# A change to a kernel

A Trainium2 kernel in raw Bass. Each change is traced through the code before it is run; then its result is given, and at the end why.

## The inputs

The reference program's inputs, by name, type and shape:

~~~text
x: float32 [12500, 128]
src: int32 [212500]
dst: int32 [212500]
edge_type_8: int32 [212500]
L0_gnn_w1: float32 [8, 128, 128]
L0_gnn_sl1: float32 [128, 128]
L0_gnn_b1: float32 [128]
L0_gnn_w2: float32 [8, 128, 128]
L0_gnn_sl2: float32 [128, 128]
L0_gnn_b2: float32 [128]
L1_gnn_W1: float32 [128, 128]
L1_gnn_b1: float32 [128]
L1_gnn_W2: float32 [128, 128]
L1_gnn_b2: float32 [128]
~~~

## The kernel

This version passes the check below. Parts that the changes do not touch are left out, as marked.

~~~python
import concourse.bass as bass
from concourse import mybir
from contextlib import ExitStack
F32 = mybir.dt.float32
I32 = mybir.dt.int32
BF16 = mybir.dt.bfloat16
U8 = mybir.dt.uint8
ALU = mybir.AluOpType
ACT = mybir.ActivationFunctionType
AX = mybir.AxisListType
P = 128
D = 128
N = 12500
E = 212500
NREL = 8
EPS = 1e-5
KG = 7
GN = 64
TN = 16
TK = TN * NREL
RING = 8
PAIR = 2
PR = RING // PAIR
PT = PAIR * KG
BUFS = 2
UN = RING * KG
TB = 119
NTB = 14
NT = TB * NTB
NG = NT // KG
IT = NG // RING
TILES = -(-E // P)
class Part:
    def __init__(self, at, tiles):
        self.at, self.tiles, self.groups = at, tiles, len(tiles)
        self.pairs = range(at, at + len(tiles) // PAIR)
    def of(self, h):
        return self.tiles[h - self.at * PAIR]
FULL = Part(0, [KG] * RING)
LEFT = Part(0, [min(KG, TILES - g * KG) for g in range(IT * RING, NG)])
LEFT_PARTS = [Part(0, LEFT.tiles[:PAIR]), Part(1, LEFT.tiles[PAIR:])]
ENDS = len(LEFT.pairs)
NGP = NG // PAIR
OFFS = 16
assert NT % KG == 0 and min(LEFT.tiles) > 0 and NG % PAIR == 0 and RING % PAIR == 0 and PR % BUFS == 0
assert LEFT.groups % PAIR == 0 and BUFS < ENDS < PR and PAIR == BUFS and PT <= OFFS
CH = 512
CB = CH // P
NCH = -(-N // CH)
LASTN = N - (NCH - 1) * CH
LASTB = -(-LASTN // P)
NB = (NCH - 1) * CB + LASTB
NPAD = NB * P
assert LASTB == 2
ACC = NPAD + GN
NODE_BITS = 5
NODES = 1 << NODE_BITS
COLS = GN // NODES + 1
SPOTS = COLS * NODES
DEG_COLS = NPAD // NODES
assert CH % NODES == 0 and NPAD % NODES == 0
DEG_PARTS = 4
DEG_ROWS = DEG_COLS // DEG_PARTS
assert DEG_COLS % DEG_PARTS == 0 and DEG_ROWS <= P
OWN = (UN - 2, UN - 1)
BY_SYNC, BY_ACT = range(2)
LIST = 16
LISTS = P // LIST
# ... lines 69 to 74 stand in the diff
TURN = PR - 1
assert LEFT_PARTS[1].at + len(LEFT_PARTS[1].pairs) == TURN and max(EARLY) <= PT + KG
class Chain:
    def __init__(self, eng, sem, base):
        self.eng, self.sem, self.base, self.n = eng, sem, base, 0
    def then(self, ins):
        ins.then_inc(self.sem, 1)
        self.n += 1
        self.eng.wait_ge(self.sem, self.base + self.n)
def gate(eng, passed):
    eng.sem_inc(passed, 1)
def bc_last(ap, n):
    return ap.unsqueeze(len(ap.shape)).broadcast_to([*ap.shape, n])
def build(nc, x, src, dst, rel, w1, sl1, b1, w2, sl2, b2, gw1, gb1, gw2, gb2, out):
    with ExitStack() as top:
        def sb(name, shape, dt=F32):
            return top.enter_context(nc.sbuf_tensor(name, shape, dt))
        def scratch(name, *shape):
            return nc.dram_tensor(name, shape, F32, kind="Internal").ap()
        x1_d, part_d, h_d = (scratch(n, NPAD, D) for n in ("x1_d", "part_d", "h_d"))
        dinv_d = scratch("dinv_d", NPAD)
        own_d = nc.dram_tensor("own_d", (IT + 1, len(OWN), P), I32, kind="Internal").ap()
        c = Shared()
        c.W = [sb("w1s", [P, NREL, D]), sb("w2s", [P, NREL, D])]
        c.SL = [sb("sl1s", [P, D]), sb("sl2s", [P, D])]
        c.B = [sb("b1s", [P, 1]), sb("b2s", [P, 1])]
        c.GW = [sb("gw1s", [P, D]), sb("gw2s", [P, D])]
        c.GB = [sb("gb1s", [P, 1]), sb("gb2s", [P, D])]
        c.ident = sb("ident", [P, P])
        c.zeros_bf = sb("zeros_bf", [P, P], BF16)
        c.zeros = c.zeros_bf[:, 0:1].broadcast_to([P, CH])
        c.one_bf = sb("one_bf", [P, 1], BF16)
        c.eps = sb("eps", [P, 1])
        c.src_i = sb("src_i", [P, NT + UN], I32)
        c.rows = sb("rows", [P, UN, D])
        c.idx = sb("idx", [P, UN], I32)
        c.node = sb("node", [P, NT])
        c.relf = sb("relf", [P, NT])
        c.lo_b = sb("lo_b", [P, NT])
        c.glo = sb("glo", [P, NG])
        c.key = sb("key", [P, NT])
        c.gs = sb("gs", [P, NG])
        c.off_i = sb("off_i", [1, NGP, OFFS], I32)
        c.gs_i = sb("gs_i", [1, NG], I32)
        c.gs8 = sb("gs8", [1, NG])
        c.list_i = [sb(f"list_i{o}", [1, P], I32) for o in range(len(OWN))]
        c.step_t, c.step_g, c.carry = sb("step_t", [P, 1]), sb("step_g", [P, 1]), sb("carry", [P, 1])
        c.found = sb("found", [NODES, DEG_COLS + COLS])
        c.deg = sb("deg", [DEG_ROWS, DEG_PARTS, NODES])
        c.dinv = sb("dinv", [P, NB])
        c.acc = sb("acc", [P, ACC])
        c.rounds_i = sb("rounds_i", [1, 2], I32)
        c.ends_i = sb("ends_i", [1, 1 + NCH], I32)
        c.top, c.own_d = top, own_d
        c.passed = top.enter_context(nc.semaphore("passed"))
        c.over = top.enter_context(nc.semaphore("over"))
        c.psum = [top.enter_context(nc.psum_tensor(f"bank{i}", [P, CH], F32)) for i in range(8)]
        c.iota = c.psum[IOTA_BANK][:, 0:TK]
        loads = [(c.W[0], w1.rearrange("r i o -> i r o")), (c.W[1], w2.rearrange("r i o -> i r o")),
                 (c.SL[0], sl1), (c.SL[1], sl2), (c.GW[0], gw1), (c.GW[1], gw2),
                 (c.B[0], b1.rearrange("(p a) -> p a", a=1)), (c.B[1], b2.rearrange("(p a) -> p a", a=1)),
                 (c.GB[0], gb1.rearrange("(p a) -> p a", a=1)), (c.GB[1], gb2.partition_broadcast(P))]
        c.early = early = Early(nc, top, c)
        last = Gathers(nc, top, c, "r3", h_d, 1, 2, 1, None)
        second = Gathers(nc, top, c, "r2", x1_d, 0, 1, PAIR, last)
        first = Gathers(nc, top, c, "r1", x, 0, 0, PAIR, second)
        with ExitStack() as ctx:
            prologue = Prologue(nc, ctx, c, early, Blocks(nc, ctx), (dst, src, rel), loads)
            tail = Tail1(nc, ctx, c, x, x1_d)
            one = relational_sum(nc, ctx, c, "r1", first, c.W[0], tail, prologue, None)
        with ExitStack() as ctx:
            tail = Tail2(nc, ctx, c, x, x1_d, part_d, h_d, dinv_d)
            two = relational_sum(nc, ctx, c, "r2", second, c.W[1], tail, None, early)
        with ExitStack() as ctx:
            tail = Tail3(nc, ctx, c, part_d, out)
# ... lines 150 to 187 left out
class Early:
    BATCH = CB
    def __init__(self, nc, top, c):
        def sb(name, shape, dt=F32):
            return top.enter_context(nc.sbuf_tensor(f"e_{name}", shape, dt))
# ... lines 193 to 195 left out
        self.chunk_in, self.spread, self.hot, self.found, self.fixed = (
            top.enter_context(nc.semaphore(f"e_{n}")) for n in ("chunk_in", "spread", "hot", "found", "fixed"))
# ... lines 198 to 213 left out
        batches, before = self.of(g)
# ... lines 215 to 236 left out
    def dve(self, dve, g):
        batches, before = self.of(g)
# ... lines 239 to 249 left out
        for b, tiles in enumerate(batches):
            dve.wait_ge(self.found, before + b + 1)
            for j, t in enumerate(tiles):
                if t % KG == 0 or j == 0:
                    dve.wait_ge(g.landed[t // KG], KG * 16)
# ... lines 255 to 261 left out
        batches, before = self.of(g)
# ... lines 263 to 265 left out
class Prologue:
    def __init__(self, nc, ctx, c, early, blocks, edges, loads):
        def sb(name, shape, dt=F32):
            return ctx.enter_context(nc.sbuf_tensor(f"p_{name}", shape, dt))
        def sem(name):
            return c.top.enter_context(nc.semaphore(f"p_{name}"))
        self.nc, self.c, self.early, self.blocks, self.edges, self.loads = nc, c, early, blocks, edges, loads
        w = NTB * P
        part = [c.acc[0:TB, i * w:(i + 1) * w] for i in range(6)]
# ... lines 275 to 278 left out
        self.own_i = sb("own_i", [IT, len(OWN), P], I32)
# ... lines 280 to 283 left out
        self.ilo, self.done, self.ends = sb("ilo", [P, IT]), sb("done", [P, IT]), sb("ends", [P, 1])
        self.iota_sb = sb("iota_sb", [P, TK])
        self.count, self.above = sb("count", [P, IT]), sb("above", [P, 1])
# ... lines 287 to 299 left out
        before = (NTB - 1) * TB
        of, r, done = self.edges[a], self.raw[a], self.raw_in[a]
# ... lines 302 to 307 left out
    def sync(self, sync):
# ... lines 309 to 313 left out
        sync.dma_start(self.own_i[:, :, :], self.edges[self.SRC][0:IT * UN * P].rearrange("(i u e) -> i u e", u=UN, e=P)[:, OWN[0]:UN, :]
                       ).then_inc(self.own_moved, 16)
        for to, of in self.loads:
            sync.dma_start(to[:], of).then_inc(self.weights_in, 16)
        sync.wait_ge(self.dve_cast, 3)
        sync.dma_start(self.c.own_d[0:IT], self.own_i[:, :, :]).then_inc(self.own_moved, 16)
        sync.dma_start(self.c.own_d[IT:IT + 1], self.own_i[0:1, :, :]).then_inc(self.own_moved, 16)
        sync.wait_ge(self.own_moved, 48)
        sync.wait_ge(self.ready, 1)
    def pool(self, pool):
# ... lines 324 to 328 left out
        pool.iota(self.count[:, :], [[1, IT]], base=1, channel_multiplier=0,
# ... lines 330 to 338 left out
    def pe(self, pe, idx_ready):
# ... lines 340 to 380 left out
        pe.transpose(c.psum[7][0:1, 0:P], self.ends[:, 0:1], c.ident[:, :]).then_inc(self.turned, 1)
# ... lines 382 to 405 left out
    def dve(self, dve, t, g):
# ... lines 407 to 437 left out
        ch.then(dve.tensor_reduce(self.ilo[:, :], c.glo[:, 0:IT * RING].rearrange("p (i h) -> p i h", h=RING), AX.X,
# ... lines 439 to 442 left out
        dve.tensor_reduce(self.ends[:, :], self.done[:, :], AX.X, ALU.max).then_inc(self.tiles, 1)
# ... lines 444 to 464 left out
        ch.then(dve.tensor_scalar(spi[:, 1:2], spi[:, 0:1], GN.bit_length() - 1, None, ALU.arith_shift_right))
# ... lines 466 to 473 left out
        for at, part in enumerate(LEFT_PARTS):
            first = IT * RING + part.at * PAIR
            ch.then(dve.tensor_reduce(sp[:, 6 + at:7 + at], c.glo[0:1, first:first + part.groups], AX.X, ALU.min))
# ... lines 477 to 484 left out
        dve.sem_inc(self.ready, 1)
# ... lines 486 to 490 left out
    gsb = bc_last(gs[:, :], KG)
    ch.then(dve.scalar_tensor_tensor(by_group(t2), gsb, float(GN - TN), by_group(start), ALU.add, ALU.min))
    ch.then(dve.tensor_scalar(c.gs8[:, :], gs[0:1, :], float(NREL), None, ALU.mult))
    by_pair = lambda ap: ap.rearrange("o (p j) -> o p j", j=PAIR)
    ch.then(dve.scalar_tensor_tensor(
        c.off_i[:, :, 0:PT].rearrange("o p (j k) -> o p j k", k=KG),
        t2[0:1, :].rearrange("o (p j k) -> o p j k", j=PAIR, k=KG), float(NREL),
        bc_last(by_pair(c.gs8[:, :]), KG), ALU.mult, ALU.subtract))
    ch.then(dve.tensor_scalar(c.gs_i[:, :], gs[0:1, :], float(NPAD), None, ALU.min))
    ch.then(dve.tensor_tensor(t2[:, :], c.node[:, :], t2[:, :], ALU.subtract))
def node_blocks(dve, c, ch, gs, b):
    ch.then(dve.tensor_copy(b.gs_low[:, :], gs[:, :]))
    ch.then(dve.tensor_scalar(b.gs_low[:, :], b.gs_low[:, :], NODES - 1, None, ALU.bitwise_and))
    ch.then(dve.tensor_copy(b.gs_block[:, :], b.gs_low[:, :]))
    ch.then(dve.tensor_tensor(b.gs_block[:, :], gs[:, :], b.gs_block[:, :], ALU.subtract))
    ch.then(dve.tensor_scalar(b.gb_i[:, :], b.gs_block[0:1, :], 1.0 / NODES, float(DEG_COLS), ALU.mult, ALU.min))
    ch.then(dve.tensor_tensor(by_group(b.spot), by_group(c.node), bc_last(b.gs_block[:, :], KG), ALU.subtract))
def windows(dve, c, ch, t, blocks):
    t1, t2 = t
    n = ch.n
    ch.then(dve.tensor_scalar(c.gs[:, :], c.glo[:, :], c.step_g[:, 0:1], None, ALU.add))
    if blocks:
        spot = blocks.spot
        node_blocks(dve, c, ch, c.gs, blocks)
        ch.then(dve.tensor_tensor(by_group(t1), by_group(c.node), bc_last(c.gs[:, :], KG), ALU.subtract))
        ch.then(dve.tensor_scalar(t2[:, :], t1[:, :], 0.0, None, ALU.is_ge))
        ch.then(dve.scalar_tensor_tensor(t2[:, :], t1[:, :], float(GN), t2[:, :], ALU.is_lt, ALU.mult))
        ch.then(dve.scalar_tensor_tensor(spot[:, :], spot[:, :], 1.0, t2[:, :], ALU.add, ALU.mult))
        ch.then(dve.tensor_scalar(c.carry[:, :], c.step_t[:, :], FAR, -1.0, ALU.mult, ALU.add))
        ch.then(dve.tensor_scalar(spot[:, :], spot[:, :], c.carry[:, 0:1], None, ALU.add))
    ch.then(dve.tensor_tensor(by_group(t1), by_group(c.lo_b), bc_last(c.gs[:, :], KG), ALU.max))
    ch.then(dve.tensor_scalar(t1[:, :], t1[:, :], c.step_t[:, 0:1], None, ALU.add))
    window_columns(dve, c, ch, c.gs, t1, t2)
    ch.then(dve.tensor_tensor(t1[:, :], c.node[:, :], t1[:, :], ALU.is_ge))
    ch.then(dve.scalar_tensor_tensor(t2[:, :], t2[:, :], float(NREL), c.relf[:, :], ALU.mult, ALU.add))
    ch.then(dve.scalar_tensor_tensor(t2[:, :], t2[:, :], 1.0, t1[:, :], ALU.add, ALU.mult))
    ch.then(dve.tensor_scalar(c.key[:, :], t2[:, :], -1.0, None, ALU.add))
    ch.then(dve.tensor_scalar(c.step_t[:, :], c.step_t[:, :], float(TN), None, ALU.add))
    ch.then(dve.tensor_scalar(c.carry[:, :], c.step_t[:, :], float(GN), float(GN), ALU.is_ge, ALU.mult))
    ch.then(dve.tensor_tensor(c.step_t[:, :], c.step_t[:, :], c.carry[:, :], ALU.subtract))
    ch.then(dve.tensor_tensor(c.step_g[:, :], c.step_g[:, :], c.carry[:, :], ALU.add))
    assert ch.n - n == window_steps(blocks)
def window_steps(blocks):
    return 28 if blocks else 16
FAR = 1048576.0
class Chunk:
    def __init__(self, q, k, m, s=0, b=CB):
        self.k, self.m, self.s, self.b, self.n = k, m, s, b, b * P
        self.last = s == 1
        self.i = q if self.last else q * (NCH - 1) + k
        self.free = m + 1 - s
        self.cols = bass.ds(k * CH, self.n)
        self.blocks = bass.ds(k * CB, b)
def last_two(q):
    m = q * NCH + (NCH - 2)
    return [Chunk(q, NCH - 2, m), Chunk(q, NCH - 1, m + 1, 1, LASTB)]
def passes_to(eng, c, k, iteration):
    since = eng.value_load(c.ends_i[0:1, bass.ds(k, 1)], min_val=0, max_val=IT)
    until = eng.value_load(c.ends_i[0:1, bass.ds(k + 1, 1)], min_val=0, max_val=IT)
    with eng.If(since < until):
        with eng.Fori(since, until) as i:
            iteration(i, FULL)
    eng.end_ifs()
def by_chunk(eng, c, q, iteration, early, late):
    def reach(k):
        passes_to(eng, c, k, iteration)
    early(eng, [Chunk(q, 0, q * NCH)])
    with eng.Fori(0, NCH - 2) as k:
        m = eng.snap(q * NCH + k)
        reach(k)
        late(eng, [Chunk(q, k, m)], [Chunk(q, k + 1, m + 1)])
    two = last_two(q)
    early(eng, two[1:])
    reach(NCH - 2)
    reach(NCH - 1)
# ... lines 566 to 571 stand in the diff
    tiles = part.of(h)
    return (tiles + 1) // 2 if part is not FULL and h >= (ENDS - 1) * PAIR else tiles
class Gathers:
    def __init__(self, nc, top, c, tag, table, which, turns, incs, then):
        def sem(name):
            return top.enter_context(nc.semaphore(f"{tag}_{name}"))
        self.c, self.table, self.which, self.incs = c, table, which, incs
        self.most = N // GN + 2 if which else 4 * (N // GN + 1) + 1
        self.turns, self.then = turns, then
        self.landed = [sem(f"landed{h}") for h in range(RING + PAIR)]
        assert [s.num - self.landed[0].num for s in self.landed] == list(range(RING + PAIR))
        self.own = [[sem(f"own{o}_{b}") for b in range(OWN_SEMS)] for o in range(len(OWN))]
        assert [s.num - self.landed[-1].num for own in self.own for s in own] == list(range(1, len(OWN) * OWN_SEMS + 1))
        self.list_in = [sem(f"list_in{o}") for o in range(len(OWN))]
        self.cleared = sem("cleared")
        self.idx_ready = sem("idx_ready")
        self.summed = sem("summed")
    def place(self, s):
        p, t = divmod(s, PT)
        return (p + self.turns * TURN) % PR * PT + t
    def start(self, pe):
        pe.sem_inc(self.summed, self.incs * PR)
    def pairs_summed(self, q, i, p):
        return q * (self.incs * NGP) + (i * (self.incs * PR) + self.incs * (p + 1))
    def cols(self, p):
        return self.c.idx[:, p * PT:(p + 1) * PT]
    def hand_over(self, act, rounds):
        act.wait_ge(self.idx_ready, rounds * ((IT + 1) * PR) + PR)
        act.sem_inc(self.then.idx_ready, PR)
    def begin(self, eng):
        if self.turns:
            eng.wait_ge(self.c.over, self.turns)
            gate(eng, self.c.passed)
    def take(self, act, p, q, i):
        act.wait_ge(self.idx_ready, (q * (IT + 1) + i - 1) * PR + p + 1)
        act.wait_ge(self.summed, self.pairs_summed(q, i, p))
        act.copy(self.cols(p), self.c.src_i[:, bass.ds(i * UN + p * PT, PT)]).then_inc(self.idx_ready, 1)
    def again(self, act, q):
        act.wait_ge(self.summed, q * (self.incs * NGP) + self.incs * (NGP + PR))
        for p in range(PR):
            self.take(act, p, q + 1, 0)
    def early(self, pool, rounds, stored):
        then, tiles = self.then, EARLY[self.then.turns]
        last, free = TURN, IT
        if tiles > PT:
            last, free = 0, IT + 1
        pool.wait_ge(self.summed, rounds * (self.incs * NGP) + self.incs * (free * PR + last + 1 - NGP))
        pool.wait_ge(stored, rounds * NCH)
        gate(pool, self.c.passed)
        for t in range(tiles):
            pool.indirect_dma_start(
                out=self.c.rows[:, then.place(t), :], out_offset=None, in_=then.table[0:HEAD, :],
# ... lines 624 to 630 stand in the diff
                pool.wait_ge(self.idx_ready, (q * (IT + 1) + i) * PR + p + 1)
                gate(pool, self.c.passed)
# ... lines 633 to 648 stand in the diff
        for own in self.own[BY_ACT]:
            pool.sem_inc(own, 1)
        one_round(0, EARLY[self.turns])
        if ready is not None:
            pool.wait_ge(ready, 1)
            gate(pool, self.c.passed)
        rounds = rounds_of(pool, self.c, self.which, self.most)
        with pool.If(rounds > 1):
            with pool.Fori(1, rounds) as q:
                pool.wait_ge(self.summed, q * (self.incs * NGP) + self.incs * PR)
                gate(pool, self.c.passed)
                landed = range(self.landed[0].num, self.landed[0].num + len(self.landed))
                pool.dma_reset(landed)
                pool.sem_clear(range(self.landed[0].num, self.own[-1][-1].num + 1))
                pool.sem_inc(self.cleared, 1)
                for own in self.own[BY_ACT]:
                    pool.sem_inc(own, 1)
                one_round(q)
        pool.end_ifs()
        if self.then is not None:
            self.early(pool, rounds, stored)
    def fetch_list(self, eng, o, i):
        eng.dma_start(self.c.list_i[o][0:1, :], self.c.own_d[bass.ds(i, 1), o, :]).then_inc(self.list_in[o], 16)
    def own_free(self, eng, o, q, i):
        eng.wait_ge(self.summed, self.pairs_summed(q, i, OWN[o] // PT))
        self.list_there(eng, o, q, i)
        gate(eng, self.c.passed)
    def list_there(self, eng, o, q, i):
        eng.wait_ge(self.list_in[o], q * (IT * 16) + i * 16 + 16 * (1 - o))
    def load_own(self, nc, eng, o, lists):
        c = self.c
        to, table = c.rows[:, self.place(OWN[o]), :].bitcast(U8), self.table.bitcast(U8).rearrange("n b -> (n b)")
        for first in [n * LIST for n in lists]:
            _, starts = nc.values_load_multi_w_load_instructions(
                c.list_i[o][0:1, first:first + LIST], engines=bass.OrderedEngineSet([eng.engine]),
                min_val=0, max_val=(N - 1) * ROW, skip_runtime_bounds_check_because="nodes of the graph")
            for row, start in enumerate(starts, first):
                eng.dma_start(to[row:row + 1, :], table[bass.ds(start, ROW)].unsqueeze(0)
                              ).then_inc(self.own[o][row // (P // OWN_SEMS)], 16)
    def wait_rows(self, pe, part, h, i, k):
        tiles, half = part.of(h), halves(part, h)
        assert OWN == (UN - 2, UN - 1)
# ... lines 691 to 697 stand in the diff
                for own in self.own[by]:
                    pe.wait_ge(own, i * rows + rows)
            elif by == BY_ACT:
                for own in self.own[by]:
                    pe.wait_ge(own, i * rows + 1)
        elif k == 0:
            pe.wait_ge(self.landed[h], (i * KG + half) * 16)
        elif k == half:
            pe.wait_ge(self.landed[RING + h % PAIR], (tiles - half) * 16)
def relational_sum(nc, ctx, c, tag, g, W, tail, prologue, early):
    def sb(name, shape, dt=F32):
        return ctx.enter_context(nc.sbuf_tensor(f"{tag}_{name}", shape, dt))
    def sem(name):
        return c.top.enter_context(nc.semaphore(f"{tag}_{name}"))
    most, summed = g.most, g.summed
    S = sb("S", [P, BUFS, PT, TK])
    agg = sb("agg", [P, RING, GN, NREL])
    t = [S[:, :, :, :].rearrange("p b k n -> p (b k n)")[:, 0:NT],
           agg[:, :, :, :].rearrange("p h n r -> p (h n r)")[:, 0:NT]]
    counts = prologue is not None
    hot = sb("hot", [P, BUFS, PT, SPOTS], BF16) if counts else None
    placed = sb("placed", [P, BUFS, PAIR, SPOTS], BF16) if counts else None
    hot_ready = sem("hot_ready")
    agg_out = sem("agg_out")
    mixed = sem("mixed")
    added = sem("added")
    counted = sem("counted")
    tallied = sem("tallied")
    steps, table_steps = sem("steps"), sem("table_steps")
    zeroed, zeros = prologue.zeroed if prologue else sem("zeroed"), 2
    agg_ps, mix_ps, cnt_ps = c.psum[0:2], c.psum[2], c.psum[5][0:NODES, 0:PAIR * COLS]
    NIT = IT + ENDS
    blocks = prologue and prologue.blocks
    def sync(sync):
        g.begin(sync)
        if prologue:
            prologue.sync(sync)
        else:
            early.sync(sync, g)
        tail.start_sync(sync)
        rows_and_chunks(nc, sync, c, g, tail, rounds_of(sync, c, 0, most))
        sync.sem_inc(c.over, 1)
    def scalar(act):
        g.begin(act)
        if prologue:
            prologue.act(act)
        tail.start_act(act)
        if early:
            early.zero(act, g, zeroed)
        rounds = rounds_of(act, c, 0, most)
        with act.Fori(0, rounds) as q:
            def iteration(i, part):
                if part is FULL:
                    indices_and_own(nc, act, g, q, i)
            by_chunk(act, c, q, iteration, tail.act_early, tail.act_late)
            g.list_there(act, BY_ACT, q, IT)
            g.again(act, q)
        tail.end_act(act, rounds)
        g.hand_over(act, rounds)
    def gpsimd(pool):
        if prologue:
            prologue.pool(pool)
        g.run(pool, prologue and prologue.ready, tail.stored)
    def tensor(pe):
        g.begin(pe)
        g.start(pe)
        pe.sem_inc(mixed, 1)
        tail.start_pe(pe)
        if prologue:
            prologue.pe(pe, g.idx_ready)
        else:
            early.pe(pe, g)
        rounds = rounds_of(pe, c, 0, most)
        with pe.Fori(0, rounds) as q:
            pe.wait_ge(hot_ready, q * NGP + 1)
            pe.wait_ge(g.cleared, q + 1)
            gate(pe, c.passed)
            def iteration(i, part):
                n = pe.snap(q * NG + i * RING)
                np = pe.snap(q * NGP + i * PR)
                def mix(at, h0, groups):
                    pe.wait_ge(agg_out, n + (h0 + groups + BUFS))
                    pe.wait_ge(added, q * NIT + i + (at + 1))
                    for r in range(NREL):
                        mm = pe.matmul(mix_ps[:, 0:groups * GN], W[:, r, :], agg[:, h0:h0 + groups, :, r],
                                       start=(r == 0), stop=(r == NREL - 1))
                    mm.then_inc(mixed, 1)
                for p in part.pairs:
                    pb = p % BUFS
                    _, offs = nc.values_load_multi_w_load_instructions(
                        c.off_i[0:1, bass.ds(i * PR + p, 1), :], engines=bass.OrderedEngineSet([pe.engine]),
                        min_val=0, max_val=(GN - TN) * NREL, skip_runtime_bounds_check_because="clamped on the chip")
                    for j in range(PAIR):
                        h = p * PAIR + j
                        pe.wait_ge(agg_out, n + (h + 1))
                        pe.matmul(agg_ps[j][:, :], c.zeros_bf[:, :], c.zeros, start=True, stop=False,
                                  skip_group_check=True)
                        if j == 0:
                            pe.wait_ge(hot_ready, np + (p + 1))
                            if counts:
                                pe.wait_ge(tallied, np + (p + 1))
                                for of in range(PAIR):
                                    for b in range(COLS):
                                        at = of * COLS + b
                                        mm = pe.matmul(cnt_ps[:, at:at + 1],
                                                       placed[:, pb, of, b * NODES:(b + 1) * NODES], c.one_bf[:, :],
                                                       start=True, stop=True)
                                mm.then_inc(counted, 1)
                        tiles = part.of(h)
                        for k in range(tiles):
                            g.wait_rows(pe, part, h, i, k)
                            mm = pe.matmul(agg_ps[j][:, bass.ds(offs[j * KG + k], TK)], c.rows[:, g.place(h * KG + k), :],
                                           S[:, pb, j * KG + k, :], start=False, stop=(k == tiles - 1),
                                           skip_group_check=True)
                        mm.then_inc(summed, 1)
                    if part is not FULL:
                        mix(p, p * PAIR, PAIR)
                if part is FULL:
                    mix(0, 0, RING)
            by_chunk(pe, c, q, iteration, tail.pe_early, tail.pe_late)
    def vector(dve):
        g.begin(dve)
        dve.sem_inc(added, 1)
        dve.sem_inc(agg_out, BUFS)
        dve.sem_inc(tallied, 1)
# ... lines 823 to 828 left out
        with dve.If(rounds > 1):
# ... lines 830 to 833 left out
        dve.end_ifs()
        def one_hot(p, q, i, ch):
            b = p % BUFS
            at = bass.ds(i * UN + p * PT, PT)
            dve.wait_ge(summed, g.pairs_summed(q, i, p - BUFS + PR))
            if counts:
                ch.then(dve.tensor_tensor(hot[:, b, :, :], spots.unsqueeze(1).broadcast_to([P, PT, SPOTS]),
                                          bc_last(blocks.spot[:, at], SPOTS), ALU.is_equal))
                with nc.allow_low_precision("counts of at most KG"):
                    dve.tensor_reduce(placed[:, b, :, :], hot[:, b, :, :].rearrange("p (j k) n -> p j n k", k=KG), AX.X,
                                      ALU.add)
            dve.tensor_tensor(S[:, b, :, :], c.iota[:, :].unsqueeze(1).broadcast_to([P, PT, TK]),
                              bc_last(c.key[:, at], TK), ALU.is_equal).then_inc(hot_ready, 1)
        spots = c.iota[:, 0:SPOTS]
        first_steps = BUFS if counts else 0
        def ahead(part, p):
            return part is FULL or p + BUFS < ENDS
        def part_steps(part):
            adds = part.groups - 1 if part is FULL else len(part.pairs) * (PAIR - 1)
            return (len(part.pairs) + sum(ahead(part, p) for p in part.pairs) if counts else 0) + adds
        left_steps = [part_steps(part) for part in LEFT_PARTS]
        round_steps = first_steps + IT * part_steps(FULL) + sum(left_steps)
        with dve.Fori(0, rounds) as q:
            with dve.If(rounds > 1):
                windows(dve, c, Chain(dve, table_steps, q * window_steps(blocks) + 2), t, blocks)
                gate(dve, c.passed)
            dve.end_ifs()
            ch = Chain(dve, steps, q * round_steps)
            for p in range(BUFS):
                one_hot(p, q, 0, ch)
            dve.wait_ge(zeroed, zeros)
            gate(dve, c.passed)
            def iteration(i, part):
                np = dve.snap(q * NGP + i * PR)
                before = left_steps[0] if part is LEFT_PARTS[1] else 0
                ch = Chain(dve, steps, q * round_steps + (i * part_steps(FULL) + (first_steps + before)))
                def load(table, most):
                    _, values = nc.values_load_multi_w_load_instructions(
                        table[0:1, bass.ds(i * RING + part.at * PAIR, part.groups)],
                        engines=bass.OrderedEngineSet([dve.engine]),
                        min_val=0, max_val=most, skip_runtime_bounds_check_because="clamped on the chip")
                    return values
                def add(at, starts):
                    dve.wait_ge(mixed, q * NIT + i + (at + 2))
                    for j, start in enumerate(starts):
                        window = c.acc[:, bass.ds(start, GN)]
                        ins = dve.tensor_tensor(window, window, mix_ps[:, j * GN:(j + 1) * GN], ALU.add)
                        if j < len(starts) - 1:
                            ch.then(ins)
                    ins.then_inc(added, 1)
                    dve.wait_ge(added, q * NIT + i + (at + 2))
                blocks_at = load(blocks.gb_i, DEG_COLS) if counts else None
                starts = load(c.gs_i, NPAD) if part is not FULL else None
                n = dve.snap(q * NG + i * RING)
                dve.wait_ge(mixed, q * NIT + i + 1)
                for p in part.pairs:
                    first = (p - part.at) * PAIR
                    for h in range(p * PAIR, (p + 1) * PAIR):
                        dve.wait_ge(summed, n + (h + 1 + RING))
                        dve.tensor_copy(agg[:, h, :, :], agg_ps[h % BUFS][:, :].rearrange("p (n r) -> p n r", r=NREL)
                                        ).then_inc(agg_out, 1)
                    if counts:
                        dve.wait_ge(counted, np + (p + 1))
                        for j in range(PAIR):
                            window = c.found[:, bass.ds(blocks_at[first + j], COLS)]
                            ins = dve.tensor_tensor(window, window, cnt_ps[:, j * COLS:(j + 1) * COLS], ALU.add)
                            if j < PAIR - 1:
                                ch.then(ins)
                        ins.then_inc(tallied, 1)
                    if ahead(part, p):
                        one_hot((p + BUFS) % PR, q, i + (p + BUFS) // PR, ch)
                    if part is not FULL:
                        add(p, starts[first:first + PAIR])
                if part is FULL:
                    add(0, load(c.gs_i, NPAD))
                gate(dve, c.passed)
                assert ch.n == part_steps(part)
            by_chunk(dve, c, q, iteration, tail.dve_early, tail.dve_late)
# ... lines 912 to 931 stand in the diff
def plain_sum(nc, ctx, c, g, tail, early):
    tag = "r3"
    def sb(name, shape, dt=F32):
        return ctx.enter_context(nc.sbuf_tensor(f"{tag}_{name}", shape, dt))
    def sem(name):
        return c.top.enter_context(nc.semaphore(f"{tag}_{name}"))
    most, summed = g.most, g.summed
    S = sb("S", [P, BUFS, PT, GN])
    hot_ready = sem("hot_ready")
    added = sem("added")
    steps, table_steps, zeroed = sem("steps"), sem("table_steps"), sem("zeroed")
    sum_ps = c.psum[0:2]
    def sync(sync):
        g.begin(sync)
        early.sync(sync, g)
        tail.start_sync(sync)
        rows_and_chunks(nc, sync, c, g, tail, rounds_of(sync, c, 1, most))
    def scalar(act):
        g.begin(act)
        early.zero(act, g, zeroed)
        rounds = rounds_of(act, c, 1, most)
        with act.Fori(0, rounds) as q:
            def iteration(i, part):
                if part is FULL:
                    indices_and_own(nc, act, g, q, i)
            by_chunk(act, c, q, iteration, tail.act_early, tail.act_late)
            g.list_there(act, BY_ACT, q, IT)
            g.again(act, q)
        tail.end_act(act, rounds)
    def gpsimd(pool):
        g.run(pool, None, None)
    def tensor(pe):
        g.begin(pe)
        g.start(pe)
        early.pe(pe, g)
        rounds = rounds_of(pe, c, 1, most)
        with pe.Fori(0, rounds) as q:
            pe.wait_ge(g.cleared, q + 1)
            gate(pe, c.passed)
            def iteration(i, part):
                np = pe.snap(q * NGP + i * PR)
                for p in part.pairs:
                    b = p % BUFS
                    pe.wait_ge(added, np + (p + 1))
                    pe.wait_ge(hot_ready, np + (p + 1))
                    for j in range(PAIR):
                        h = p * PAIR + j
                        tiles = part.of(h)
                        for k in range(tiles):
                            g.wait_rows(pe, part, h, i, k)
                            mm = pe.matmul(sum_ps[b][:, j * GN:(j + 1) * GN], c.rows[:, g.place(h * KG + k), :],
                                           S[:, b, j * KG + k, :], start=(k == 0), stop=(k == tiles - 1))
                    mm.then_inc(summed, 1)
            by_chunk(pe, c, q, iteration, tail.pe_early, tail.pe_late)
    def vector(dve):
        g.begin(dve)
        dve.sem_inc(added, BUFS)
        tail.start_dve(dve)
        early.dve(dve, g)
        dve.memset(c.step_g[:, :], 0.0).then_inc(table_steps, 1)
        dve.wait_ge(table_steps, 1)
        rounds = rounds_of(dve, c, 1, most)
        def one_hot(p, q, i):
            dve.wait_ge(summed, g.pairs_summed(q, i, p - BUFS + PR))
            dve.tensor_tensor(
                S[:, p % BUFS, :, :], c.iota[:, 0:GN].unsqueeze(1).broadcast_to([P, PT, GN]),
                bc_last(c.key[:, bass.ds(i * UN + p * PT, PT)], GN), ALU.is_equal).then_inc(hot_ready, 1)
        per_table = 4
        with dve.Fori(0, rounds) as q:
            ch = Chain(dve, table_steps, q * per_table + 1)
            ch.then(dve.tensor_scalar(c.gs[:, :], c.glo[:, :], c.step_g[:, 0:1], None, ALU.add))
            ch.then(dve.tensor_scalar(c.gs_i[:, :], c.gs[0:1, :], float(NPAD), None, ALU.min))
            ch.then(dve.tensor_tensor(by_group(c.key), by_group(c.node), bc_last(c.gs[:, :], KG), ALU.subtract))
            ch.then(dve.tensor_scalar(c.step_g[:, :], c.step_g[:, :], float(GN), None, ALU.add))
            assert ch.n == per_table
            for p in range(BUFS):
                one_hot(p, q, 0)
            dve.wait_ge(zeroed, 2)
            gate(dve, c.passed)
            def iteration(i, part):
                np = dve.snap(q * NGP + i * PR)
                ch = Chain(dve, steps, np * (PAIR - 1) + part.at * (PAIR - 1))
                _, starts = nc.values_load_multi_w_load_instructions(
                    c.gs_i[0:1, bass.ds(i * RING + part.at * PAIR, part.groups)], engines=bass.OrderedEngineSet([dve.engine]),
                    min_val=0, max_val=NPAD, skip_runtime_bounds_check_because="clamped on the chip")
                for p in part.pairs:
                    dve.wait_ge(summed, np + (p + 1 + PR))
                    for j in range(PAIR):
                        window = c.acc[:, bass.ds(starts[(p - part.at) * PAIR + j], GN)]
                        ins = dve.tensor_tensor(window, window, sum_ps[p % BUFS][:, j * GN:(j + 1) * GN], ALU.add)
                        if j < PAIR - 1:
                            ch.then(ins)
                    ins.then_inc(added, 1)
                    dve.wait_ge(added, np + (p + 1 + BUFS))
                    if part is FULL or p + BUFS < ENDS:
                        one_hot((p + BUFS) % PR, q, i + (p + BUFS) // PR)
                gate(dve, c.passed)
            by_chunk(dve, c, q, iteration, tail.dve_early, tail.dve_late)
# ... lines 1030 to 1038 left out
def load_rows(eng, to, table, ch, landed):
    if table.shape[0] == N:
        of, to = rows_of_all(table, to, ch)
        eng.dma_start(to, of).then_inc(landed, 16)
    else:
        eng.dma_start(to[:, :, :], rows(table, ch)).then_inc(landed, 16)
def rows_in(ch, tables=1):
    return (ch.i + 1) * (16 * tables)
def rows_and_chunks(nc, sync, c, g, tail, rounds):
    with sync.Fori(0, rounds) as q:
# ... lines 1049 to 1063 left out
        with sync.Fori(1, NCH - 2) as k:
# ... lines 1065 to 1094 left out
class Sets:
# ... lines 1096 to 1105 left out
    def sem(self, name):
        return self.c.top.enter_context(self.nc.semaphore(f"{self.tag}_{name}"))
    def sems(self, name):
        return [self.sem(f"{name}{s}") for s in range(2)]
class Tail1:
# ... lines 1111 to 1123 left out
    def start_sync(self, sync):
        sync.sem_inc(self.x_turned, 1)
        sync.sem_inc(self.stored, 1)
# ... lines 1127 to 1135 left out
    def settle(self, sync, ch):
        sync.wait_ge(self.out, ch.m * 16 + 16)
        sync.sem_inc(self.stored, 1)
# ... lines 1139 to 1162 left out
    def start_dve(self, dve):
        dve.sem_inc(self.y_done, 1)
# ... lines 1165 to 1182 left out
class Tail2:
# ... lines 1184 to 1205 left out
    def start_sync(self, sync):
        sync.sem_inc(self.x_turned, 1)
        sync.sem_inc(self.res_done, 1)
        sync.sem_inc(self.stored, 1)
# ... lines 1210 to 1230 left out
    def settle(self, sync, ch):
        sync.wait_ge(self.out, ch.m * 32 + 32)
        sync.sem_inc(self.stored, 1)
# ... lines 1234 to 1283 left out
    def start_dve(self, dve):
        dve.sem_inc(self.p_done, 1)
# ... lines 1286 to 1295 left out
    def dve_late(self, dve, chunks, ahead):
# ... lines 1297 to 1308 left out
        for ch in chunks:
            dve.wait_ge(self.res_done, ch.m + 2)
            stats(dve, steps, c.passed, self.rr[ch.s], self.st[ch.s], self.mv[ch.s], ch.b)
            dve.sem_inc(self.var_done, 1)
        for ch in chunks:
# ... lines 1314 to 1316 left out
            dve.sem_inc(self.z_done, 1)
# ... lines 1318 to 1340 left out
class Tail3:
# ... lines 1342 to 1352 left out
    def start_sync(self, sync):
        sync.sem_inc(self.r_done, 1)
        sync.sem_inc(self.stored, 1)
# ... lines 1356 to 1363 left out
        to, of = rows_of_all(self.result, o, ch)
        sync.dma_start(to, of).then_inc(self.out, 16)
    def settle(self, sync, ch):
        sync.wait_ge(self.out, ch.m * 16 + 16)
        sync.sem_inc(self.stored, 1)
# ... lines 1369 to 1392 left out
    def dve_late(self, dve, chunks, ahead):
# ... lines 1394 to 1404 left out
        for ch in chunks:
            dve.wait_ge(self.r_done, ch.m + 2)
            stats(dve, steps, c.passed, self.rr[ch.s], self.st[ch.s], self.mv[ch.s], ch.b)
            dve.sem_inc(self.var_done, 1)
        for ch in chunks:
# ... lines 1410 to 1413 left out
            dve.sem_inc(self.o_done, 1)
# ... lines 1415 to 1446 left out
~~~

## The check

Each version is built for the chip and then run in the instruction-level simulator with its race detector on. The run must end, and the outputs must be finite and agree with the reference within bounds. A version can fail by a data race, a semaphore race, a deadlock, NaN or inf, wrong values, a read of memory that it has not written, or a refusal by the build. The simulator fills memory that was never written with NaN and refuses most reads of bytes that still belong to an earlier tile. The race detector takes semaphore waits and drains, with what follows from them, as order. Queue order serves between TensorE's matmuls and transposes, except in the row-tile case below; on another engine it does not order a compute instruction's write after an earlier compute instruction's read, whatever the distance. It also counts as data races, when nothing orders them, two engines on one PSUM bank and 32-partition quadrant, reads included; two matmuls from different row tiles of one tiling mode into one bank and quadrant; and two Pool instructions in which different Q7 cores both read or both write the same 16 partitions, the cores being counted from each operand's start partition. A wait on an engine's compute instruction covers its earlier compute instructions. Most reads of SBUF or PSUM bytes last written under another tensor's name are refused, padding included.

## Change 1, to the kernel above

~~~diff
--- before.py
+++ after.py
@@ -69,6 +69,8 @@
 AT_ONCE = (3, 3, 1)
 OWN_SEMS = 2
 ROW = 4 * D
+ENDING_BITS = (IT - 1).bit_length()
+ENDING = 1 << ENDING_BITS
 IOTA_BANK = 3
 HEAD = (NCH - 1) * CH
 EARLY = [0, PT, PT + KG]
@@ -566,6 +568,8 @@
     for part, chunk in zip(LEFT_PARTS, two):
         iteration(IT, part)
         late(eng, [chunk], [])
+def ends_of(i):
+    return (i + (ENDING - (IT - 1))) >> ENDING_BITS
 def rounds_of(eng, c, which, most):
     return eng.value_load(c.rounds_i[0:1, which:which + 1], min_val=1, max_val=most)
 def halves(part, h):
@@ -624,7 +628,7 @@
                 in_offset=bass.IndirectOffsetOnAxis(ap=self.c.early.idx[:, t:t + 1], axis=0)
             ).then_inc(then.landed[t // KG], 16)
     def run(self, pool, ready, stored):
-        def iteration(q, i, part, skip=0, first=False):
+        def iteration(q, i, part, skip=0, others=()):
             for p in part.pairs:
                 if (p + 1) * PT <= skip:
                     continue
@@ -633,16 +637,17 @@
                 for h in range(p * PAIR, (p + 1) * PAIR):
                     for k in range(part.of(h)):
                         s, slot = h * KG + k, h if k < halves(part, h) else RING + h % PAIR
-                        if s < skip or (part is FULL and s in (OWN[:BY_ACT] if first else OWN)):
+                        if s < skip or (part is FULL and s in others):
                             continue
                         pool.indirect_dma_start(
                             out=self.c.rows[:, self.place(s), :], out_offset=None, in_=self.table[:, :],
                             in_offset=bass.IndirectOffsetOnAxis(ap=self.c.idx[:, s:s + 1], axis=0)
                         ).then_inc(self.landed[slot], 16)
         def one_round(q, skip=0):
-            iteration(q, 0, FULL, skip, first=True)
-            with pool.Fori(1, IT) as i:
-                iteration(q, i, FULL)
+            iteration(q, 0, FULL, skip, OWN[:BY_ACT])
+            with pool.Fori(1, IT - 1) as i:
+                iteration(q, i, FULL, others=OWN)
+            iteration(q, IT - 1, FULL, others=OWN[:BY_ACT])
             iteration(q, IT, LEFT)
         self.begin(pool)
         pool.sem_inc(self.cleared, 1)
@@ -691,7 +696,7 @@
         if part is FULL and h == RING - 1:
             gathered = KG - len(OWN)
             if k == 0:
-                pe.wait_ge(self.landed[h], i * (gathered * 16) + (gathered + 1) * 16)
+                pe.wait_ge(self.landed[h], i * (gathered * 16) + ends_of(i) * 16 + (gathered + 1) * 16)
             by = k - gathered
             rows = P // OWN_SEMS * 16
             if by == BY_SYNC:
@@ -912,20 +917,26 @@
         tail.end_dve(dve)
     return Programs(sync, scalar, gpsimd, tensor, vector)
 def indices_and_own(nc, act, g, q, i):
+    ends = ends_of(i)
     at_once = AT_ONCE[g.turns]
     own = range(at_once, LISTS)
-    with act.If(i > 0):
+    with act.If(i > ends * IT):
         g.load_own(nc, act, BY_ACT, own[:-4])
+    act.end_ifs()
+    with act.If(i > IT - 2):
+        g.list_there(act, BY_ACT, q, i)
+        for share in g.own[BY_ACT]:
+            act.sem_inc(share, P // OWN_SEMS * 16)
     act.end_ifs()
     for p in range(PR):
         g.take(act, p, q, i + 1)
         if p < PR // 2:
-            with act.If(i > 0):
+            with act.If(i > ends * IT):
                 g.load_own(nc, act, BY_ACT, own[-4:][2 * p:2 * p + 2])
             act.end_ifs()
         if p == PR // 2:
             g.fetch_list(act, BY_ACT, i + 1)
-    with act.If(i < IT - 1):
+    with act.If(i < IT - 2):
         g.own_free(act, BY_ACT, q, i + 1)
         g.load_own(nc, act, BY_ACT, range(at_once))
     act.end_ifs()
~~~

### Trace

1. The hunks in order.
 - Constants: `ENDING_BITS`, `ENDING`.
 - `ends_of(i)`: new index expression.
 - `run`: `first` becomes `others`. The last FULL trip is peeled, so Pool gathers slot 55 there, touching `rows`, `idx` and `landed[7]`.
 - `wait_rows`: the threshold on `landed[7]` gains `ends_of(i) * 16`.
 - `indices_and_own`: own loads by Activation are dropped for the last FULL trip. A list wait and `sem_inc` on `own[BY_ACT]` are added, and the last guard becomes `IT - 2`.

2. Constants. NT = 119·14 = 1666, NG = 238, IT = 29, LEFT has 6 groups, UN = 56 and OWN = (54, 55). `(IT - 1).bit_length()` of 28 is 5, so ENDING = 32 and `ends_of(i) = (i + 4) >> 5`. i=0 gives 0, i=27 gives 31>>5 = 0, i=28 gives 1 and i=29 gives 1. The step sits at the last FULL trip. Operands stay non-negative.

3. Who fetches slot 55 on each trip? Pool: i=0 with others (54,) gathers 55. i=1..27 has others OWN, so neither own slot. i=28 has others (54,) and gathers 55. Activation loads trip i+1 at the end of call i if i < 27, so trips 1..27. It loads the rest in call i when `i > ends * IT`: 0 > 0 false, 1..27 > 0 true, 28 > 29 false. Every trip has exactly one writer of slot 55, and no trip is half loaded. Slot 54 remains with sync, whose hidden lines are not in the diff.

4. `landed[7]` counts. Slot 55 has h=7, k=6, `halves` = 7, so slot index 7. Trip 0 brings 6·16 = 96; the wait is 0+0+96. Trip 1 brings 176; the wait is 80+96 = 176. Trip 27 brings (6+135)·16 = 2256; the wait is 2160+96 = 2256. Trip 28 brings 2256+96 = 2352; the wait is 2240+16+96 = 2352. Each wait needs all increments issued so far. Could trip 28's increments meet trip 27's wait? Pool waits `idx_ready >= (q*30+28)*4+4` before them. That value comes from `take(3, q, 28)`, which waits for `summed` through pair 3 of trip 27, after PE's own wait. No mixing. LEFT has h up to 5 and its second halves use slots 8 and 9, so `landed[7]` is untouched afterwards.

5. `own[BY_ACT]` counts. Pool adds 1 at the round's start. Each loaded trip adds 64 rows·16 = 1024 to each share. PE waits `i * rows + 1`: trip 0 wants 1, trip 1 wants 1025, trip 27 wants 27649, and trip 28 wants 28673. After trips 1..27 the share holds 27649; `act.sem_inc(share, P // OWN_SEMS * 16)` adds 1024, giving 28673. Equal, and lower than sync's final 29696.

6. Does that increment let PE pass trip 27's wait while rows are still landing? This would be both a data race and a semaphore race. In call 27 Activation runs `take(act, 3, q, 28)`, waiting `summed >= pairs_summed(q, 28, 3)`. With the starting PR that means trip 27's pair 3 is summed. The matmul of its tile 55 follows both share waits in PE program order. For PAIR increments both sides double: 2·(112+4) = 232, minus the start 8, is 224 = 28·8 groups, the same point. Only then does call 28 begin, with its `If(i > IT - 2)`. The suspicion ends on that `wait_ge` in `take`.

7. Reuse of the slot's bytes. Pool's write to `rows[:, place(55), :]` on trip 28 needs `idx_ready` from `take(3, q, 28)`. That take follows PE's read, and PE's read followed the landing of all 128 row DMAs of trip 27. The Trainium skill's DMA page asks for the full completion count between dependent DMAs; the share waits demand it. `idx` column 55 is copied with the other 13 of its pair from `src_i` column 28·56+55 = 1623, below TILES = 1661. The next overwrite of that column is `take(3, q, 29)`, gated on trip 28's pair 3 being summed, itself behind the 2352 wait.

8. The list buffer. `own_free(…, 28)` used to be reached in call 27 and held the wait for list 28. Without it, list 29's DMA in call 28 could overlap list 28's DMA in the same `list_i[1]`. The new `g.list_there(act, BY_ACT, q, i)` at i=28 waits 448 + q·464, which is the fetches from calls 0..27. It stands before `fetch_list` at p == 2. The round's end waits 29·16. Trip 27's list is read in call 27 at p=0 and 1, before fetch 28 is issued at p=2; list 27 was awaited by `own_free` in call 26. The other removed wait, on `summed` for trip 28 pair 3, is repeated by `take(3, q, 28)`.

9. Further rounds. Pool clears `landed` and `own` after `summed >= q*incs*NGP + incs*PR`, that is, after every sum of the round. PE's trip 28 share waits consumed Activation's increments, so these precede the clear. Next-round DMA increments to the share follow trip 0's sum, which lies behind `cleared`. A late `sem_inc` cannot land after the clear.

10. Early gathers for the next table. `EARLY` 14 with one more turn writes places in the next 14-slot pair, including the physical slot just gathered. Pool waits for rounds·119·incs + incs·(29·4+4−119), which less the start is all 116 FULL pairs of the last round. Tile 55 of trip 28 is covered. For 21 tiles `free` becomes IT+1, later still.

11. Builder matters. `ends_of` needs shift-right on an index expression, and `If(i > ends * IT)` compares two expressions, as `since < until` does. `sem_inc` receives 1024; the printed code elsewhere gives it small values. The Trainium skill does not say that such an increment is too large. Python int i works in the peeled Pool calls. Activation gets an extra branch, each closed by `end_ifs`. The list wait is followed by `sem_inc`, so it is not left at a branch. No tensor is added.

12. Weighing. Ownership, both semaphore totals, buffer reuse and the list fetch all agree. The riskiest new access is Pool's gather into slot 55 on trip 28 over rows that Activation loaded on trip 27; it is closed by `act.wait_ge(self.summed, self.pairs_summed(q, i, p))` through `idx_ready`. The matching software increment of 1024 is closed by the same wait. The remaining doubt is the builder's handling of that constant and of the shift. The forecast is a pass.

Verdict before the run: it passes the check (chance of passing: 85 in 100).

### Result

The version passed the check. It also gave the right result on a Trainium2 chip.

## Why change 1 passed

A near version failed with a data race:

~~~text
RaceCondition: Single-core race (core 0)
WRITE(list_i1) without proper synchronization with prior op WRITE(list_i1) that updates r1_list_in1 to 448, but this WRITE only waited on r1_list_in1 >= 432. Both are SDMA packets (numbered per (queue, engine) ring, over the whole run, in the order their producers registered them): prior is packets on HWDGE queue of Activation (qActDynamicHW) engines 0 (#3486 on engine 0); current is packets on HWDGE queue of Activation (qActDynamicHW) engines 0 (#3487 on engine 0): same ring (engine 0), but no packet from #3486 up to (not including) #3487 carries DMB or WB, and a bit on the later packet itsel [cut]
[cut]
~~~

From that version to this one:

~~~diff
--- before.py
+++ after.py
@@ -924,4 +924,9 @@
         g.load_own(nc, act, BY_ACT, own[:-4])
     act.end_ifs()
+    with act.If(i > IT - 2):
+        g.list_there(act, BY_ACT, q, i)
+        for share in g.own[BY_ACT]:
+            act.sem_inc(share, P // OWN_SEMS * 16)
+    act.end_ifs()
     for p in range(PR):
         g.take(act, p, q, i + 1)
@@ -935,8 +940,4 @@
         g.own_free(act, BY_ACT, q, i + 1)
         g.load_own(nc, act, BY_ACT, range(at_once))
-    act.end_ifs()
-    with act.If(i > IT - 2):
-        for own in g.own[BY_ACT]:
-            act.sem_inc(own, P // OWN_SEMS * 16)
     act.end_ifs()
 def plain_sum(nc, ctx, c, g, tail, early):
~~~

`list_i[1]` is one buffer that every trip refills, and each refill must wait for the fetch before it. In call 27 the kernel before the change ran `g.own_free(act, BY_ACT, q, i + 1)`, whose `list_there` waits for 28·16 = 448. The new guard `i < IT - 2` removes that call, so the last wait left by it is call 26's, for 27·16 = 432. In call 28, `g.fetch_list(act, BY_ACT, i + 1)` then writes the buffer again.

The near version did exactly that. Its message names the prior write that brings `r1_list_in1` to 448 and a second write that waited only for 432, on the same ring. Here `g.list_there(act, BY_ACT, q, i)` under `i > IT - 2` waits for 448 before that fetch.

The deciding rule is in the message and on the Trainium skill's DMA page: two DMAs through one engine and queue are not ordered, and the completion semaphore is the order.

The other counts also close. `landed[7]` reaches 2352 on trip 28, as awaited. Each Activation share stands at 27649 and the software adds 1024, giving 28673. `take` for trip 28 waits for trip 27's last sum before either the increment or Pool's gather.

The trace in hindsight. The forecast was right. Step 8 decided it: it named the lost wait, the overlap of the two list fetches, and 448 at i = 28. Step 8 leaves out that call 27 also reads trip 27's list in `g.load_own(nc, act, BY_ACT, own[:-4])`, before the loop over `p` and so still ahead of fetch 28. Steps 4 to 7 recount correctly. Step 3 left sync's handling of slot 54 to lines not printed. Step 11 left open whether the builder takes the shift and an increment of 1024; the passing build, simulator run and chip run settle these for this kernel.

To carry over. When a change skips a load on one trip, list every wait inside the skipped call and check whether a later DMA that still runs, here the next fetch into the same list buffer, relied on it.
